# A change to a kernel

A Trainium2 kernel in raw Bass. Each change is traced through the code before it is run; then its result is given, and at the end why.

## The inputs

The reference program's inputs, by name, type and shape:

~~~text
L0_attn_inputs: float32 [4, 1024, 128]
L0_attn_nu_log: float32 [128]
L0_attn_theta_log: float32 [128]
L0_attn_B_re: float32 [128, 128]
L0_attn_B_im: float32 [128, 128]
L0_attn_C_re: float32 [128, 128]
L0_attn_C_im: float32 [128, 128]
L0_attn_D: float32 [128]
L0_attn_gamma_log: float32 [128]
L0_ffn_router_w: float32 [8, 128]
L0_ffn_router_b: float32 [8]
L0_ffn_w1: float32 [8, 1024, 128]
L0_ffn_b1: float32 [8, 1024]
L0_ffn_w2: float32 [8, 128, 512]
L0_ffn_b2: float32 [8, 128]
~~~

## The kernel

This version passes the check below. Parts that the changes do not touch are left out, as marked.

~~~python
from contextlib import ExitStack
import concourse.bass as bass
from concourse import mybir
FP32 = mybir.dt.float32
FP16 = mybir.dt.float16
I32 = mybir.dt.int32
ACT = mybir.ActivationFunctionType
ALU = mybir.AluOpType
AX = mybir.AxisListType.X
P = 128
BATCH, SEQ = 4, 1024
TOK = BATCH * SEQ
GT = SEQ // P
NE, HID, TOPK = 8, 512, 2
HB = HID // P
SLOT = 256
NTILE = TOPK * TOK // SLOT + NE - 1
REG = TOK + SLOT
ROWW = P + 2
WS = 16.0
OUTSIDE = 1 << 20
BIG = 3.0e38
TWO_PI = 6.283185307179586
PI = 3.14159274
LOG2_E, LN2_HIGH, LN2_LOW = 1.4426950408889634, 0.693359375, -2.12194440e-4
TWO_PI_PARTS = (6.28125, 0.0019350051879882812, 3.0199159819e-7)
EPS = 1e-5
BUFS = 2
STEP = 4
PEEL = 6
H0, H1 = 1, 1 + (NTILE - PEEL) // STEP
REST = PEEL + (H1 - H0) * STEP
HALF = SEQ // 2
CHUNK = 4
NC = SEQ // CHUNK
CQ = GT // CHUNK
TURNS = SEQ.bit_length() - 1
def macaron_block(nc, x, nu_log, theta_log, b_re, b_im, c_re_t, c_im_t, d_vec, gamma_log,
                  router_t, router_b, w1_t, b1_t, w2_t, b2, out):
    ctx = ExitStack()
    with ctx:
        def sb(name, shape, dt=FP32):
            return ctx.enter_context(nc.sbuf_tensor(name, shape, dt))
        def sem(name):
            return ctx.enter_context(nc.semaphore(name))
        rows_dram = [nc.dram_tensor(f"rows{f}", [NE * REG + SLOT, ROWW], FP32, kind="Internal").ap() for f in range(2)]
        y_dram = [nc.dram_tensor(f"y{f}", [TOPK * TOK, P], FP32, kind="Internal").ap() for f in range(2)]
        xres = sb("xres", [P, BATCH, GT, P])
        yin = sb("yin", [P, 2, TOPK, GT, P])
        xn = sb("xn", [P, 2, GT, P])
        xnt = sb("xnt", [P, 3, SEQ])
        rows = sb("rows", [P, TOPK, BATCH, GT, ROWW])
        bn = sb("bn", [P, GT, 6])
        mv = sb("mv", [P, 2, GT, 2])
# ... lines 55 to 58 left out
        ident = sb("ident", [P, P])
        ident16 = sb("ident16", [P, P], FP16)
        before = sb("before", [P, P], FP16)
        ones16 = sb("ones16", [P, P], FP16)
        w1h = sb("w1h", [P, NE * 2 * HID], FP16)
        w1l = sb("w1l", [P, NE * 2 * HID], FP16)
# ... lines 65 to 73 left out
        rev_f = sb("rev_f", [P, 2 * NE + NTILE])
        dest_i = sb("dest_i", [P, TOPK, BATCH, GT], I32)
        lg = sb("lg", [P, GT, NE])
        m1 = sb("m1", [P, GT])
# ... lines 78 to 87 left out
        den = sb("den", [P, GT])
        wk = sb("wk", [P, TOPK, GT])
        slotf = sb("slotf", [P, GT, NE])
        slot1 = sb("slot1", [P, GT])
        slot_i = sb("slot_i", [P, TOPK, 2, BATCH, GT], I32)
        cnt = sb("cnt", [P, NE])
        cnt_i = sb("cnt_i", [P, NE], I32)
# ... lines 95 to 101 left out
        toff_i = sb("toff_i", [P, 2, NTILE], I32)
        tex_i = sb("tex_i", [P, 2, NTILE], I32)
        pad_i = sb("pad_i", [P, 2, NE], I32)
        padrow = sb("padrow", [P, 2, ROWW])
        xt = sb("xt", [P, STEP, 2, ROWW])
        dest = sb("dest", [P, STEP, 2], I32)
        weight = sb("weight", [P, STEP, 2])
        xt_t = sb("xt_t", [P, BUFS, 2, SLOT], FP16)
        gate = sb("gate", [P, HB, SLOT])
        act = sb("act", [P, HB, SLOT])
        yout = sb("yout", [P, STEP, 2, P])
        b_pow = sb("b_pow", [P, 2, CHUNK, P])
        bt_pow = sb("bt_pow", [P, 2, CHUNK, P])
        c_pow = sb("c_pow", [P, 2, CHUNK + 1, P])
        k_lag = sb("k_lag", [P, CHUNK, P])
        diag_d = sb("diag_d", [P, P])
        vec = sb("vec", [P, 4])
        lam = sb("lam", [P, 4])
        double = sb("double", [P, TURNS])
        trig = sb("trig", [P, 8, TURNS])
        turns_i = sb("turns_i", [P, TURNS], I32)
        ex = sb("ex", [P, 3, 4])
        ex_i = sb("ex_i", [P, 2, 4], I32)
        radius = sb("radius", [P, 3])
        power = sb("power", [P, 4, CHUNK])
        ctab = sb("ctab", [P, NC])
        stab = sb("stab", [P, NC])
        states = sb("states", [P, 2, 2, NC + 1])
        b2b = yin[0:2, 0, :, :, :].rearrange("p k t d -> p k (t d)")
        b2h = yin[0:2, 1, :, :, :].rearrange("p k t d -> p k (t d)").bitcast(FP16)
        ge_hi, ge_lo = [b[:, :, :].rearrange("p j s -> p (j s)")[:, 0:NTILE * NE].rearrange("p (t e) -> p t e", e=NE)
                        for b in (gate, act)]
        gate_flat, act_flat = [b[:, :, :].rearrange("p j s -> p (j s)") for b in (gate, act)]
        rot = [gate_flat[:, i * NC:(i + 1) * NC] for i in range(4)]
        yre, yim = [act_flat[:, i * NC:(i + 1) * NC] for i in range(2)]
        scaled = [b[:, i * P:(i + 1) * P] for b in (gate_flat, act_flat) for i in range(2 * HID // P)]
        acth = sb("acth", [P, BUFS, HB, SLOT], FP16)
        actl = sb("actl", [P, BUFS, HB, SLOT], FP16)
        bank = [ctx.enter_context(nc.psum_tensor(f"bank{i}", [P, 512], FP32)) for i in range(8)]
        up_ps, y_ps, t_ps = bank[0:4], bank[4:6], bank[6:8]
        rows16 = rows[:, :, :, :, 0:P].bitcast(FP16)
        xt16 = xt[:, :, :, 0:P].bitcast(FP16)
        logit_ps, rank_ps = bank[2], bank[3]
        t16 = [t[:, :].bitcast(FP16) for t in t_ps]
        s_xin = [sem(f"s_xin{g}") for g in range(BATCH)]
        s_small = sem("s_small")
        s_w = [sem(f"s_w{i}") for i in range(2)]
        s_pool = sem("s_pool")
        s_b2 = sem("s_b2")
        s_const = sem("s_const")
        s_ones = sem("s_ones")
        s_wh = sem("s_wh")
        s_wl = sem("s_wl")
        s_b1u = sem("s_b1u")
        s_rstd = sem("s_rstd")
        s_xn = sem("s_xn")
        s_tr = sem("s_tr")
        s_xnt = sem("s_xnt")
        s_hi = sem("s_hi")
        s_low = sem("s_low")
        s_ypair = sem("s_ypair")
        s_logit = sem("s_logit")
        s_lg = sem("s_lg")
        s_dif = sem("s_dif")
        s_edif = sem("s_edif")
        s_oh = sem("s_oh")
        s_rank = sem("s_rank")
        s_slot = sem("s_slot")
        s_sent = sem("s_sent")
        s_cnt = sem("s_cnt")
        s_tab = sem("s_tab")
        s_pad = sem("s_pad")
        s_chain = sem("s_chain")
        s_xt = [sem(f"s_xt{i}") for i in range(STEP)]
        s_t = sem("s_t")
        s_xtt = sem("s_xtt")
        s_dest = sem("s_dest")
        s_bias = [sem(f"s_bias{i}") for i in range(STEP)]
        s_up = [sem(f"s_up{j}") for j in range(HB)]
        s_gate = [sem(f"s_gate{j}") for j in range(HB)]
        s_act = [sem(f"s_act{j}") for j in range(HB)]
        s_acth = [sem(f"s_acth{i}") for i in range(2)]
        s_actl = [sem(f"s_actl{i}") for i in range(2)]
        s_down = sem("s_down")
        s_yout = sem("s_yout")
        s_ygo = sem("s_ygo")
        s_xgo = sem("s_xgo")
        s_ysent = [sem(f"s_ysent{i}") for i in range(STEP)]
        s_yin = [sem(f"s_yin{i}") for i in range(2)]
        s_x1 = sem("s_x1")
        s_x1_pool = sem("s_x1_pool")
        s_row = sem("s_row")
        s_bpow = sem("s_bpow")
        s_btr = sem("s_btr")
        s_bt = sem("s_bt")
        s_bu = sem("s_bu")
        s_bud = sem("s_bud")
        s_prod = sem("s_prod")
        s_cx = sem("s_cx")
        s_x2 = sem("s_x2")
        s_x3 = sem("s_x3")
        s_out = sem("s_out")
        order = [("ffn", 0, g) for g in range(BATCH)]
        order += [("lru", 0, 0), ("lru", 0, 1)]
        for g in range(BATCH):
            order += [("ffn", 1, g)] + ([("lru", 0, g + 2)] if g + 2 < BATCH else [])
        number = {inst: n for n, inst in enumerate(order)}
        def xnt_of(n):
            kind, f, g = order[n]
            return g % 2 if kind == "lru" else 2
        def sent_before(f, tile):
            count = lambda n: (n - tile % STEP + STEP - 1) // STEP
            return f * count(NTILE) + count(tile)
        def added(n):
            if 0 < n < BATCH:
                return s_x1_pool, n
            return s_x1, 1 if n == 0 else n - BATCH + 2
        def wait(eng, semaphore, value):
            if not (isinstance(value, int) and value <= 0):
                eng.wait_ge(semaphore, value)
        def expert_tiles(eng, f, tile):
            def peeled(t):
                tile(t, t, lambda u: f * NTILE + t + u, lambda u, each: each * sent_before(f, t + u))
            for t in range(PEEL):
                peeled(t)
            with eng.Fori(H0, H1) as h:
                made = {}
                def value(step, const):
                    if (step, const) not in made:
                        made[step, const] = eng.snap(h * step + const)
                    return made[step, const]
                for t in range(PEEL, PEEL + STEP):
                    tile(t, value(STEP, t - STEP), lambda u: value(STEP, f * NTILE + t + u - STEP),
                         lambda u, each: value(each, each * (sent_before(f, t + u) - 1)))
            for t in range(REST, NTILE):
                peeled(t)
        block = ctx.enter_context(nc.Block())
        @block.sync
        def _(sp):
            small = [(rwt[:, :], router_t), (rbb[:, :], router_b.partition_broadcast(P)),
                     (b1g[:, :, :], b1_t), (b2b[:, 0, :], b2.partition_broadcast(2)),
                     (b_pow[:, 0, 0, :], b_re), (b_pow[:, 1, 0, :], b_im), (c_pow[:, 0, 0, :], c_re_t), (c_pow[:, 1, 0, :], c_im_t),
                     (vec[:, 0:1], nu_log), (vec[:, 1:2], theta_log), (vec[:, 3:4], d_vec), (vec[:, 2:3], gamma_log)]
            for g in range(BATCH):
                for c in range(2):
                    ts = slice(c * GT // 2, (c + 1) * GT // 2)
                    sp.dma_start(xres[:, g, ts, :], x[g].rearrange("(p t) d -> p t d", p=P)[:, ts, :])\
                        .then_inc(s_xin[g], 16)
                if g == 0:
                    for dst, src in small:
                        sp.dma_start(dst, src).then_inc(s_small, 16)
            for e in range(NE):
                if e >= 2:
                    sp.wait_ge(s_wl, 2 * (e - 1))
                sp.dma_start(wst[:, e % 2, 0:2 * HID], w1_t[:, e, :]).then_inc(s_w[e % 2], 16)
                sp.dma_start(wst[:, e % 2, 2 * HID:], w2_t[:, e, :]).then_inc(s_w[e % 2], 16)
            for f in range(2):
                sp.wait_ge(s_tab, f + 1)
                for e in range(NE):
                    row0 = sp.value_load(pad_i[0:1, f, e:e + 1], min_val=0, max_val=NE * REG - SLOT)
                    sp.dma_start(rows_dram[f][bass.ds(row0, SLOT), :].rearrange("(p r) w -> p r w", r=2),
                                 padrow[:, :, :]).then_inc(s_pad, 16)
                sp.dma_start(rows_dram[f][NE * REG:NE * REG + SLOT, :].rearrange("(p r) w -> p r w", r=2),
                             padrow[:, :, :]).then_inc(s_pad, 16)
                sp.wait_ge(s_sent, 16 * TOPK * BATCH * GT * (f + 1))
                sp.wait_ge(s_pad, 16 * (NE + 1) * (f + 1))
                def load(t, s, n, dma):
                    row0 = sp.value_load(toff_i[0:1, f, bass.ds(s, 1)], min_val=0, max_val=NE * REG)
                    wait(sp, s_t, n(1 - STEP))
                    wait(sp, s_dest, n(1 - STEP))
                    sp.dma_start(xt[:, t % STEP, :, :],
                                 rows_dram[f][bass.ds(row0, SLOT), :].rearrange("(p r) w -> p r w", r=2))\
                        .then_inc(s_xt[t % STEP], 16)
                    expert = sp.value_load(tex_i[0:1, f, bass.ds(s, 1)], min_val=0, max_val=NE - 1)
                    wait(sp, s_act[HB - 1], n(1 - STEP))
                    sp.dma_start(bias[:, t % STEP, :].unsqueeze(1), b1g[:, bass.ds(expert, 1), :])\
                        .then_inc(s_bias[t % STEP], 16)
                sp.wait_ge(s_b1u, 1)
                expert_tiles(sp, f, load)
                for t in range(NTILE - STEP, NTILE):
                    sp.wait_ge(s_ysent[t % STEP], 32 * (sent_before(f, t) + 1))
                for g in range(BATCH):
                    n = f * BATCH + g
                    if n >= 2:
                        sp.wait_ge(*added(n - 2))
                    for k in range(TOPK):
                        sp.dma_start(yin[:, n % 2, k, :, :],
                                     y_dram[f].rearrange("(k b p t) d -> k b p t d", k=TOPK, b=BATCH, p=P)[k, g])\
                            .then_inc(s_yin[n % 2], 16)
            for g in range(BATCH):
                sp.wait_ge(*added(BATCH + g))
                sp.dma_start(out[g].rearrange("(p t) d -> p t d", p=P), xres[:, g, :, :]).then_inc(s_out, 16)
            sp.wait_ge(s_out, 16 * BATCH)
        @block.gpsimd
        def _(pool):
            pool.memset(ident[:, :], 0.0).then_inc(s_pool, 1)
            pool.memset(before[:, :], 1.0).then_inc(s_pool, 1)
            pool.iota(rev_i[:, 0:NE], pattern=[[-1, NE]], base=NE, channel_multiplier=0).then_inc(s_pool, 1)
            pool.iota(rev_i[:, NE:2 * NE], pattern=[[REG, NE]], base=0, channel_multiplier=0).then_inc(s_pool, 1)
            pool.iota(rev_i[:, 2 * NE:], pattern=[[1, NTILE]], base=0, channel_multiplier=0).then_inc(s_pool, 1)
            pool.iota(dest_i[:, :, :, :], pattern=[[TOK, TOPK], [SEQ, BATCH], [1, GT]], base=0,
                      channel_multiplier=GT).then_inc(s_pool, 1)
            pool.wait_ge(s_pool, 2)
            pool.affine_select(out=ident[:, :], in_=ident[:, :], compare_op=ALU.not_equal, fill=1.0, base=0,
                               pattern=[[-1, P]], channel_multiplier=1).then_inc(s_pool, 1)
            pool.affine_select(out=before[:, :], in_=before[:, :], compare_op=ALU.is_gt, fill=0.0, base=0,
                               pattern=[[1, P]], channel_multiplier=-1).then_inc(s_pool, 1)
            pool.memset(ones16[:, :], 1.0).then_inc(s_pool, 1)
            for m in range(TURNS):
                ins = pool.memset(double[:, m:m + 1], float(1 << m))
            ins.then_inc(s_pool, 1)
            def send_rows(f, g):
                pool.wait_ge(s_slot, f * BATCH + g + 1)
                for k in range(TOPK):
                    if k > 0:
                        pool.wait_ge(s_row, f * BATCH + g + 1)
                    for t in range(GT):
                        pool.indirect_dma_start(
                            out=rows_dram[f], out_offset=bass.IndirectOffsetOnAxis(ap=slot_i[:, k, f, g, t:t + 1], axis=0),
                            in_=rows[:, k, g, t, :], in_offset=None).then_inc(s_sent, 16)
            last_row = pool.to_reg(TOPK * TOK - 1)
            def take_meta(t, n, dma):
                pool.wait_ge(s_xt[t % STEP], dma(STEP, 16))
                wait(pool, s_ysent[t % STEP], dma(0, 32))
                pool.sem_inc(s_xgo, 1)
                pool.tensor_copy(dest[:, t % STEP, :], xt[:, t % STEP, :, P])
                pool.tensor_copy(weight[:, t % STEP, :], xt[:, t % STEP, :, P + 1]).then_inc(s_dest, 1)
            def send_y(f, t, n):
                pool.wait_ge(s_yout, n(1))
                pool.sem_inc(s_ygo, 1)
                for r in range(2):
                    pool.indirect_dma_start(
                        out=y_dram[f],
                        out_offset=bass.IndirectOffsetOnAxis(ap=dest[:, t % STEP, r:r + 1], axis=0),
                        in_=yout[:, t % STEP, r, :], in_offset=None, bounds_check=last_row,
                        oob_is_err=False).then_inc(s_ysent[t % STEP], 16)
            def pair_outputs(f, g):
                n = f * BATCH + g
                pool.wait_ge(s_yin[n % 2], 16 * TOPK * (n // 2 + 1))
                pool.tensor_tensor(yin[:, n % 2, 0, :, :], yin[:, n % 2, 0, :, :], yin[:, n % 2, 1, :, :],
                                   ALU.add).then_inc(s_ypair, 1)
            def add_outputs(f, g):
                n = f * BATCH + g
                pool.wait_ge(s_ypair, n + 1)
                pool.tensor_tensor(xres[:, g, :, :], xres[:, g, :, :], yin[:, n % 2, 0, :, :], ALU.add)\
                    .then_inc(s_x1_pool, 1)
            for f in range(2):
                for g in range(BATCH):
                    send_rows(f, g)
                take_meta(0, lambda u: f * NTILE + u, lambda u, each: each * sent_before(f, u))
                def tile(t, s, n, dma):
                    if t + 1 < NTILE:
                        take_meta(t + 1, lambda u: n(u + 1), lambda u, each: dma(u + 1, each))
                    send_y(f, t, n)
                expert_tiles(pool, f, tile)
                for g in range(BATCH):
                    pair_outputs(f, g)
                    if f == 0 and g > 0:
                        add_outputs(f, g)
        @block.scalar
        def _(act_e):
            def normalise(n):
                kind, f, g = order[n]
                act_e.wait_ge(s_rstd, n + 1)
                if n >= 2:
                    act_e.wait_ge(s_tr, 2 * (n - 1))
                    kind2, f2, g2 = order[n - 2]
                    if kind2 == "ffn":
                        act_e.wait_ge(s_low, f2 * BATCH + g2 + 1)
                for t in range(GT):
                    ins = nc.scalar.activation(xn[:, n % 2, t, :], xres[:, g, t, :], ACT.Identity,
                                               scale=rstd[:, n % 2, t:t + 1], bias=shift[:, n % 2, t:t + 1])
                    if t % 4 == 3:
                        ins.then_inc(s_xn, 1)
            def transposed(n):
                kind, f, g = order[n]
                if kind == "ffn" and f * BATCH + g > 0:
                    act_e.wait_ge(s_logit, f * BATCH + g)
                if kind == "lru" and g >= 2:
                    act_e.wait_ge(s_cx, 2 * (g - 1))
                for c in range(2):
                    act_e.wait_ge(s_tr, 2 * n + c + 1)
                    nc.scalar.copy(xnt[:, xnt_of(n), c * HALF:(c + 1) * HALF], t_ps[c][:, :]).then_inc(s_xnt, 1)
            def high_part(f, g):
                n = number["ffn", f, g]
                act_e.wait_ge(s_xn, 2 * n + 2)
                if f > 0:
                    act_e.wait_ge(s_sent, 16 * TOPK * BATCH * GT)
                nc.scalar.copy(rows16[:, 0, g, :, 0:P], xn[:, n % 2, :, :]).then_inc(s_hi, 1)
            def rows_of(f, g):
                normalise(number["ffn", f, g])
                transposed(number["ffn", f, g])
                high_part(f, g)
            def table_for(function, n):
                nc.scalar.activation(unused[:, n:n + 1], ones8[:, 0:1], function)
            def second_row(f, g):
                act_e.wait_ge(s_low, f * BATCH + g + 1)
                nc.scalar.copy(rows16[:, 1, g, :, :], rows16[:, 0, g, :, :]).then_inc(s_row, 1)
            def exp_dif(f, g):
                q = f * BATCH + g
                act_e.wait_ge(s_dif, q + 1)
                nc.scalar.activation(edif[:, q % 2, :], dif[:, q % 2, :], ACT.Exp).then_inc(s_edif, 1)
            def weight_high(e):
                act_e.wait_ge(s_w[e % 2], 32 * (e // 2 + 1))
                nc.scalar.mul(w1h[:, e * 2 * HID:(e + 1) * 2 * HID], wst[:, e % 2, 0:2 * HID], WS).then_inc(s_wh, 1)
                nc.scalar.mul(w2h[:, e * HB * P:(e + 1) * HB * P], wst[:, e % 2, 2 * HID:], WS).then_inc(s_wh, 1)
            act_e.wait_ge(s_ones, 1)
            table_for(ACT.Exp, 0)
            rows_of(0, 0)
            for g in range(BATCH):
                if g + 1 < BATCH:
                    rows_of(0, g + 1)
                exp_dif(0, g)
                second_row(0, g)
                for e in (2 * g, 2 * g + 1):
                    weight_high(e)
            nc.scalar.mul(b2b[:, 1, :], b2b[:, 0, :], WS * WS).then_inc(s_b2, 1)
            act_e.wait_ge(s_b2, 1)
            nc.scalar.copy(b2h[:, 0, 0:NE * P], b2b[:, 1, :]).then_inc(s_b2, 1)
            act_e.wait_ge(s_b2, 2)
            nc.scalar.mul(b2h[:, 1, 0:NE * P], b2h[:, 0, 0:NE * P], ident[0:2, 0:1]).then_inc(s_b2, 1)
            def gates(t, j, n):
                act_e.wait_ge(s_up[j], n(1))
                nc.scalar.activation(gate[:, j, :], up_ps[j][:, 0:SLOT], ACT.Silu, scale=1.0 / WS,
                                     bias=bias[:, t % STEP, j:j + 1]).then_inc(s_gate[j], 1)
            def act_high(t, half, n):
                act_e.wait_ge(s_act[2 * half + 1], n(1))
                if half == 0:
                    wait(act_e, s_down, n(1 - BUFS))
                nc.scalar.copy(acth[:, t % BUFS, 2 * half:2 * half + 2, :],
                               act[:, 2 * half:2 * half + 2, :]).then_inc(s_acth[half], 1)
            def weighted(t, n, dma):
                act_e.wait_ge(s_dest, n(1))
                wait(act_e, s_ysent[t % STEP], dma(0, 32))
                act_e.wait_ge(s_down, n(1))
                for r in range(2):
                    ins = nc.scalar.mul(yout[:, t % STEP, r, :], y_ps[t % BUFS][:, r * P:(r + 1) * P],
                                        weight[:, t % STEP, r:r + 1])
                ins.then_inc(s_yout, 1)
            def tile(t, s, n, dma):
                act_e.wait_ge(s_bias[t % STEP], dma(STEP, 16))
                gates(t, 0, n)
                gates(t, 1, n)
                gates(t, 2, n)
                act_high(t, 0, n)
                gates(t, 3, n)
                act_high(t, 1, n)
                if t >= 1:
                    weighted(t - 1, lambda u: n(u - 1), lambda u, each: dma(u - 1, each))
            for f in range(2):
                if f > 0:
                    table_for(ACT.Exp, 2)
                    for i in range(2):
                        act_e.wait_ge(s_btr, i + 1)
                        nc.scalar.copy(bt_pow[:, i, :, :].rearrange("p k d -> p (k d)"), y_ps[i][:, :]).then_inc(s_bt, 1)
                    act_e.wait_ge(s_btr, 3)
                    nc.scalar.copy(k_lag[:, :, :].rearrange("p k d -> p (k d)"), up_ps[3][:, :]).then_inc(s_bt, 1)
                    for g in range(2):
                        normalise(number["lru", 0, g])
# ... lines 461 to 474 left out
        def _(dve):
            count = [0]
            def link(ins):
                count[0] += 1
                ins.then_inc(s_chain, 1)
                dve.wait_ge(s_chain, count[0])
            V = nc.vector
            def over_e(a):
                return a.unsqueeze(2).to_broadcast([P, GT, NE])
            def over_t(a):
                return a.unsqueeze(1).to_broadcast([P, GT, NE])
            V.memset(ones8[:, :], 1.0).then_inc(s_ones, 1)
            V.memset(seen[:, :, 0, :], 0.0)
            link(V.memset(padrow[:, :, :], 0.0))
            link(V.memset(padrow[:, :, P:P + 1], float(OUTSIDE)))
            dve.wait_ge(s_pool, 9)
            V.tensor_copy(ident16[:, :], ident[:, :]).then_inc(s_const, 1)
            link(V.tensor_copy(rev_f[:, :], rev_i[:, :]))
            for k in range(TOPK):
                for g in range(BATCH):
                    ins = V.tensor_copy(rows[:, k, g, :, P:P + 1],
                                        dest_i[:, k, g, :].unsqueeze(2))
            link(ins)
            def measure(n):
                kind, f, g = order[n]
                for t in range(GT):
                    ins = V.bn_stats(bn[:, t, :], xres[:, g, t, :])
                link(ins)
                for t in range(GT):
                    ins = V.bn_aggr(mv[:, n % 2, t, :], bn[:, t, :])
                link(ins)
# ... lines 506 to 521 left out
            def statistics(n):
                measure(n)
                scales(n, 1)
            def row_parts(f, g):
                n = number["ffn", f, g]
                dve.wait_ge(s_hi, f * BATCH + g + 1)
                V.tensor_tensor(rows16[:, 0, g, :, P:2 * P], xn[:, n % 2, :, :], rows16[:, 0, g, :, 0:P],
                                ALU.subtract).then_inc(s_low, 1)
            def pick(o, m):
                link(V.tensor_reduce(m[:, :], lg[:, :, :], AX, ALU.max))
                link(V.tensor_tensor(tmp8[:, :, :], lg[:, :, :], over_e(m[:, :]), ALU.is_ge))
                link(V.tensor_tensor(tmp8[:, :, :], tmp8[:, :, :], over_t(rev_f[:, 0:NE]), ALU.mult))
                link(V.tensor_reduce(rr[:, :], tmp8[:, :, :], AX, ALU.max))
                link(V.tensor_tensor(o[:, :, :], tmp8[:, :, :], over_e(rr[:, :]), ALU.is_equal))
            def choose(f, g):
                q = f * BATCH + g
                dve.wait_ge(s_logit, q + 1)
                link(V.tensor_tensor(lg[:, :, :], logit_ps[:, 0:GT * NE].rearrange("p (t e) -> p t e", e=NE),
                                     over_t(rbb[:, :]), ALU.add))
                pick(oh1, m1)
# ... lines 542 to 550 left out
            def weights_and_slots(f, g):
# ... lines 552 to 555 left out
                link(V.tensor_tensor(wk[:, 1, :], wk[:, 0, :], edif[:, q % 2, :], ALU.mult))
                for k in range(TOPK):
                    link(V.tensor_copy(rows[:, k, g, :, P + 1:P + 2], wk[:, k, :].unsqueeze(2)))
                dve.wait_ge(s_rank, q + 1)
                link(V.tensor_tensor(slotf[:, :, :], rank_ps[:, 0:GT * NE].rearrange("p (t e) -> p t e", e=NE),
# ... lines 561 to 568 left out
            def tile_table(f):
# ... lines 570 to 577 left out
                def grid(a):
                    return a.unsqueeze(1).to_broadcast([P, NTILE, NE])
                link(V.tensor_tensor(ge_hi[:, :, :], tiles.unsqueeze(2).to_broadcast([P, NTILE, NE]),
                                     grid(upto[:, :]), ALU.is_ge))
                link(V.tensor_reduce(tex[:, :], ge_hi[:, :, :], AX, ALU.add))
                link(V.tensor_tensor(ntile[:, :], upto[:, :], ntile[:, :], ALU.subtract))
                link(V.tensor_tensor(ge_lo[:, :, :], tiles.unsqueeze(2).to_broadcast([P, NTILE, NE]),
                                     grid(ntile[:, :]), ALU.is_ge))
                link(V.tensor_tensor(ge_lo[:, :, :], ge_lo[:, :, :], ge_hi[:, :, :], ALU.subtract))
# ... lines 587 to 598 left out
            def weight_low(e):
                for i, (hi, lo, a, b) in enumerate(((w1h, w1l, 0, 2 * HID), (w2h, w2l, 2 * HID, 2 * HID + HB * P))):
                    w = b - a
                    dve.wait_ge(s_wh, 2 * e + i + 1)
                    V.scalar_tensor_tensor(lo[:, e * w:(e + 1) * w], wst[:, e % 2, a:b], WS, hi[:, e * w:(e + 1) * w],
                                           ALU.mult, ALU.subtract).then_inc(s_wl, 1)
            def horner(acc, z, coefficients):
                link(V.tensor_scalar(acc, z, coefficients[0], None, ALU.mult))
                for c in coefficients[1:-1]:
                    link(V.scalar_tensor_tensor(acc, acc, c, z, ALU.add, ALU.mult))
                link(V.tensor_scalar(acc, acc, coefficients[-1], None, ALU.add))
# ... lines 610 to 625 left out
            def magnitudes():
                exponential(lam[:, 0:3], vec[:, 0:3], 3)
                link(V.tensor_scalar(lam[:, 0:1], lam[:, 0:1], -1.0, None, ALU.mult))
                exponential(radius[:, 0:1], lam[:, 0:1], 1)
                link(V.tensor_tensor(radius[:, 1:2], radius[:, 0:1], radius[:, 0:1], ALU.mult))
                link(V.tensor_tensor(radius[:, 2:3], radius[:, 1:2], radius[:, 1:2], ALU.mult))
                V.tensor_scalar(diag_d[:, :], ident[:, :], vec[:, 3:4], None, ALU.mult)
                for i in range(2):
                    V.tensor_scalar(b_pow[:, i, 0, :], b_pow[:, i, 0, :], lam[:, 2:3], None, ALU.mult)
                V.memset(states[:, :, :, 0:1], 0.0)
                link(V.tensor_scalar(c_pow[:, 1, 0, :], c_pow[:, 1, 0, :], -1.0, None, ALU.mult))
            def turns_of_angle():
                dve.wait_ge(s_pool, 10)
                link(V.tensor_scalar(angle, double[:, :], lam[:, 1:2], None, ALU.mult))
                link(V.tensor_scalar(turns_i[:, :], angle, 1.0 / TWO_PI, None, ALU.mult))
# ... lines 641 to 694 left out
            def turn_tables():
                V.memset(ctab[:, 0:1], 1.0)
                link(V.memset(stab[:, 0:1], 0.0))
                for m in range(NC.bit_length() - 1):
                    n, a = 1 << m, m + CHUNK.bit_length() - 1
                    c_n, s_n = c_all[:, a:a + 1], s_all[:, a:a + 1]
                    V.tensor_scalar(rot[0][:, 0:n], stab[:, 0:n], s_n, None, ALU.mult)
                    link(V.tensor_scalar(rot[1][:, 0:n], ctab[:, 0:n], s_n, None, ALU.mult))
                    V.scalar_tensor_tensor(ctab[:, n:2 * n], ctab[:, 0:n], c_n, rot[0][:, 0:n],
                                           ALU.mult, ALU.subtract)
                    link(V.scalar_tensor_tensor(stab[:, n:2 * n], stab[:, 0:n], c_n, rot[1][:, 0:n],
                                                ALU.mult, ALU.add))
            def add_outputs(f, g):
                n = f * BATCH + g
                if f == 0 and g > 0:
                    dve.wait_ge(*added(n))
                    return
                dve.wait_ge(s_ypair, n + 1)
                V.tensor_tensor(xres[:, g, :, :], xres[:, g, :, :], yin[:, n % 2, 0, :, :], ALU.add).then_inc(s_x1, 1)
                dve.wait_ge(*added(n))
            def recurrence(g):
                dve.wait_ge(s_bu, g + 1)
                w_re, w_im = [ps[:, 0:NC].rearrange("n (q p) -> n p q", q=CQ) for ps in up_ps[0:2]]
                by_chunk = lambda a: a.rearrange("n (p q) -> n p q", q=CQ)
                V.tensor_tensor(by_chunk(rot[0]), by_chunk(ctab[:, :]), w_re, ALU.mult)
                V.tensor_tensor(by_chunk(rot[1]), by_chunk(stab[:, :]), w_im, ALU.mult)
                V.tensor_tensor(by_chunk(rot[2]), by_chunk(ctab[:, :]), w_im, ALU.mult)
                V.tensor_tensor(by_chunk(rot[3]), by_chunk(stab[:, :]), w_re, ALU.mult).then_inc(s_bud, 1)
                dve.wait_ge(s_bud, g + 1)
                V.tensor_tensor(rot[0], rot[0], rot[1], ALU.add)
                link(V.tensor_tensor(rot[2], rot[2], rot[3], ALU.subtract))
                decay = radius[:, 2:3].to_broadcast([P, NC])
                V.tensor_tensor_scan(yre, decay, rot[0], 0.0, ALU.mult, ALU.add)
                link(V.tensor_tensor_scan(yim, decay, rot[2], 0.0, ALU.mult, ALU.add))
# ... lines 729 to 736 left out
            def add_recurrence(g):
                for c in range(2):
                    dve.wait_ge(s_cx, 2 * g + c + 1)
                    sl = xres[:, g, 4 * c:4 * c + 4, :].rearrange("p t d -> p (t d)")
                    ins = V.tensor_tensor(sl, sl, y_ps[c][:, :], ALU.add)
                ins.then_inc(s_x2, 1)
                dve.wait_ge(s_x2, g + 1)
            def first_statistics(g):
                dve.wait_ge(s_xin[g], 32)
                statistics(g)
# ... lines 747 to 755 left out
                    weight_low(2 * g - 2)
                weights_and_slots(0, g)
                if g > 0:
                    weight_low(2 * g - 1)
            tile_table(0)
            for e in (NE - 2, NE - 1):
                weight_low(e)
            dve.wait_ge(s_b2, 3)
            link(V.tensor_tensor(b2b[:, 0, :], b2b[:, 1, :], b2h[:, 0, 0:NE * P], ALU.subtract))
            V.scalar_tensor_tensor(b2p[:, :], b2b[:, 0, :], ident[0:2, 1:2], b2h[:, 1, 0:NE * P],
                                   ALU.mult, ALU.add).then_inc(s_b2, 1)
            magnitudes()
            turns_of_angle()
            def take_tile(t, n):
                dve.wait_ge(s_t, n(1))
                V.tensor_copy(xt_t[:, t % BUFS, :, :].rearrange("p a s -> p (a s)"),
                              t16[t % BUFS][:, 0:2 * SLOT]).then_inc(s_xtt, 1)
            def activate(t, j, n):
                wait(dve, s_actl[j // 2], n(0))
                dve.wait_ge(s_gate[j], n(1))
                V.scalar_tensor_tensor(act[:, j, :], up_ps[j][:, SLOT:], bias[:, t % STEP, HB + j:HB + j + 1],
                                       gate[:, j, :], ALU.add, ALU.mult).then_inc(s_act[j], 1)
            def act_low(t, half, n):
                dve.wait_ge(s_acth[half], n(1))
                h2 = slice(2 * half, 2 * half + 2)
                V.tensor_tensor(actl[:, t % BUFS, h2, :], act[:, h2, :], acth[:, t % BUFS, h2, :],
                                ALU.subtract).then_inc(s_actl[half], 1)
            def tile(t, s, n, dma):
                if t < NTILE - 1:
                    take_tile(t + 1, lambda u: n(u + 1))
                for j in range(3):
                    activate(t, j, n)
                act_low(t, 0, n)
                activate(t, 3, n)
                act_low(t, 1, n)
            for f in range(2):
                if f > 0:
                    power_matrices()
                    turn_tables()
                    for g in range(2):
                        add_outputs(0, g)
                        statistics(number["lru", 0, g])
                    add_outputs(0, 2)
                    measure(number["lru", 0, 2])
                    recurrence(0)
                    for g in range(BATCH):
                        ffn = number["ffn", 1, g]
                        add_recurrence(g)
                        measure(ffn)
                        scales(ffn, 2 if g + 2 < BATCH else 1)
                        if 0 < g < BATCH - 1:
                            weights_and_slots(1, g - 1)
                        if g + 1 < BATCH:
                            recurrence(g + 1)
                        if g == 0:
                            add_outputs(0, 3)
                            measure(number["lru", 0, 3])
                        row_parts(1, g)
                        choose(1, g)
                        if g >= BATCH - 2:
                            weights_and_slots(1, g)
                    tile_table(1)
                take_tile(0, lambda u: f * NTILE + u)
                expert_tiles(dve, f, tile)
            for g in range(BATCH):
                add_outputs(1, g)
        @block.tensor
        def _(pe):
            T = nc.tensor
            def transpose_rows(n):
                for c in range(2):
                    pe.wait_ge(s_xn, 2 * n + c + 1)
                    if n >= 1:
                        pe.wait_ge(s_xnt, 2 * (n - 1) + c + 1)
                    for j in range(4):
                        ins = T.transpose(t_ps[c][:, j * P:(j + 1) * P], xn[:, n % 2, 4 * c + j, :], ident[:, :])
                    ins.then_inc(s_tr, 1)
            def logits(f, g):
                n, q = number["ffn", f, g], f * BATCH + g
                pe.wait_ge(s_xnt, 2 * n + 2)
                if q >= 1:
                    pe.wait_ge(s_oh, q)
                for t in range(GT):
                    ins = T.matmul(logit_ps[:, t * NE:(t + 1) * NE], xnt[:, 2, t * P:(t + 1) * P], rwt[:, :],
                                   start=True, stop=True)
                ins.then_inc(s_logit, 1)
            def rank(f, g):
                q = f * BATCH + g
                pe.wait_ge(s_oh, q + 1)
                if q >= 1:
                    pe.wait_ge(s_slot, q)
                ranks = rank_ps[:, 0:GT * NE].rearrange("p (t e) -> p t e", e=NE)
                T.matmul(ranks, before[:, :], oh[:, q % 2, :, :], start=True, stop=False)
                for t in range(GT - 1):
                    m = GT - 1 - t
                    T.matmul(ranks[:, t + 1:, :], ones16[:, :],
                             oh[:, q % 2, t, :].unsqueeze(1).to_broadcast([P, m, NE]), start=False, stop=False)
                T.matmul(ranks, ones16[:, :], seen[:, f, g, :].unsqueeze(1).to_broadcast([P, GT, NE]),
                         start=False, stop=True).then_inc(s_rank, 1)
                if g == BATCH - 1:
                    pe.wait_ge(s_lg, q + 1)
                    pe.wait_ge(s_slot, q + 1)
                    T.matmul(rank_ps[:, 128:128 + NE], ones16[:, :], seen[:, f, BATCH, :],
                             start=True, stop=True).then_inc(s_cnt, 1)
            pe.wait_ge(s_const, 1)
            transpose_rows(0)
            pe.wait_ge(s_small, 16 * 12)
            for g in range(BATCH):
                logits(0, g)
                if g + 1 < BATCH:
                    transpose_rows(g + 1)
                rank(0, g)
            def lru_matrices():
                pe.wait_ge(s_bpow, 1)
                pe.wait_ge(s_yout, NTILE)
                for i in range(2):
                    for k in range(CHUNK):
                        ins = T.transpose(y_ps[i][:, k * P:(k + 1) * P], b_pow[:, i, k, :], ident[:, :])
                    ins.then_inc(s_btr, 1)
                for k in range(CHUNK):
                    o = up_ps[3][:, k * P:(k + 1) * P]
                    if k == 0:
                        T.matmul(o, ident[:, :], diag_d[:, :], start=True, stop=False)
                    T.matmul(o, b_pow[:, 0, 0, :], c_pow[:, 0, k, :], start=(k > 0), stop=False)
                    ins = T.matmul(o, b_pow[:, 1, 0, :], c_pow[:, 1, k, :], start=False, stop=True)
                ins.then_inc(s_btr, 1)
            def bu(g):
                n = number["lru", 0, g]
                pe.wait_ge(s_xnt, 2 * n + 2)
                if g > 0:
                    pe.wait_ge(s_bud, g)
                tokens = xnt[:, xnt_of(n), :].rearrange("d (q j p) -> d j q p", q=CQ, j=CHUNK)
                for i in range(2):
                    for j in range(CHUNK):
                        ins = T.matmul(up_ps[i][:, 0:NC], bt_pow[:, i, CHUNK - 1 - j, :], tokens[:, j, :, :],
                                       start=(j == 0), stop=(j == CHUNK - 1))
                ins.then_inc(s_bu, 1)
            def cx(g, from_tokens):
                if from_tokens and g > 0:
                    pe.wait_ge(s_x2, g)
                if not from_tokens:
                    pe.wait_ge(s_prod, g + 1)
                for q in range(CQ):
                    for j in range(CHUNK):
                        o = y_ps[q][:, j * P:(j + 1) * P]
                        if from_tokens:
                            for i in range(j + 1):
                                t = q * CHUNK + i
                                T.matmul(o, xnt[:, g % 2, t * P:(t + 1) * P], k_lag[:, j - i, :],
                                         start=(j == 0 and i == 0), stop=False)
                        else:
                            for i in range(2):
                                ins = T.matmul(o, states[:, g % 2, i, q:q + CQ * (P - 1) + 1:CQ],
                                               c_pow[:, i, j + 1, :], start=False,
                                               stop=(j == CHUNK - 1 and i == 1))
                    if not from_tokens:
                        ins.then_inc(s_cx, 1)
            def transpose_tile(t, n, landed):
                pe.wait_ge(s_xt[t % STEP], landed)
                for a in range(2):
                    for r in range(2):
                        ins = T.transpose(t16[t % BUFS][:, (2 * a + r) * P:(2 * a + r + 1) * P],
                                          xt16[:, t % STEP, r, a * P:(a + 1) * P], ident16[:, :])
                ins.then_inc(s_t, 1)
            def expert_of(f, s):
                return nc.values_load(tex_i[0:1, f, bass.ds(s, 1)], engines=[mybir.EngineType.PE], min_val=0,
                                      max_val=NE - 1,
                                      skip_runtime_bounds_check_because="VectorE made the table's experts: "
                                      "0 .. NE, and at most NE - 1")
            def up(e_reg, t, n):
                for j in range(HB):
                    for half in range(2):
                        at = pe.snap(e_reg * (2 * HID) + (half * HID + j * P))
                        if t == 0 and j == 0 and half == 0:
                            pe.wait_ge(s_xtt, n(1))
                        if half == 0:
                            wait(pe, s_act[j], n(0))
                        o = up_ps[j][:, half * SLOT:(half + 1) * SLOT]
                        T.matmul(o, w1h[:, bass.ds(at, P)], xt_t[:, t % BUFS, 0, :], start=True, stop=False)
                        T.matmul(o, w1h[:, bass.ds(at, P)], xt_t[:, t % BUFS, 1, :], start=False, stop=False)
                        ins = T.matmul(o, w1l[:, bass.ds(at, P)], xt_t[:, t % BUFS, 0, :], start=False, stop=True)
                    ins.then_inc(s_up[j], 1)
            def down(e_reg, t, n):
                at = [pe.snap(e_reg * (HB * P) + c * P) for c in range(HB)]
                bias_at = pe.snap(e_reg * P)
                pe.wait_ge(s_actl[1], n(1))
                for r in range(2):
                    o = y_ps[t % BUFS][:, r * P:(r + 1) * P]
                    rs = slice(r * P, (r + 1) * P)
                    T.matmul(o, ones16[0:2, :], b2p[:, bass.ds(bias_at, P)], start=True, stop=False)
                    for c in range(HB):
                        T.matmul(o, acth[:, t % BUFS, c, rs], w2h[:, bass.ds(at[c], P)], start=False, stop=False)
                        T.matmul(o, acth[:, t % BUFS, c, rs], w2l[:, bass.ds(at[c], P)], start=False, stop=False)
                        ins = T.matmul(o, actl[:, t % BUFS, c, rs], w2h[:, bass.ds(at[c], P)], start=False,
                                       stop=(c == HB - 1))
                ins.then_inc(s_down, 1)
            def tile(f, t, s, n, dma, kept):
                if t < NTILE - 1:
                    transpose_tile(t + 1, lambda u: n(u + 1), dma(1 + STEP, 16))
                e_reg = expert_of(f, s)
                up(e_reg, t, n)
                if t >= 1:
                    last = kept["expert"] if t - 1 in kept else expert_of(f, s - 1)
                    down(last, t - 1, lambda u: n(u - 1))
                kept.clear()
                kept[t] = True
                kept["expert"] = e_reg
            for f in range(2):
                b = f * NTILE
                if f > 0:
                    lru_matrices()
                    transpose_rows(number["lru", 0, 0])
                    pe.wait_ge(s_bt, 2)
                    bu(0)
                    transpose_rows(number["lru", 0, 1])
                    pe.wait_ge(s_bt, 3)
                    cx(0, True)
                    cx(0, False)
                    for g in range(BATCH):
                        if g + 1 < BATCH:
                            bu(g + 1)
                            cx(g + 1, True)
                        transpose_rows(number["ffn", 1, g])
                        logits(1, g)
                        if g + 2 < BATCH:
                            transpose_rows(number["lru", 0, g + 2])
                        if g + 1 < BATCH:
                            cx(g + 1, False)
                        rank(1, g)
                else:
                    pe.wait_ge(s_wl, 2 * NE)
                    pe.wait_ge(s_b2, 4)
                pe.wait_ge(s_tab, f + 1)
                transpose_tile(0, lambda u: b + u, 16 * (sent_before(f, 0) + 1))
                kept = {}
                def run(t, s, n, dma):
                    if t in (PEEL, REST):
                        kept.clear()
                    tile(f, t, s, n, dma, kept)
                expert_tiles(pe, f, run)
                down(expert_of(f, NTILE - 1), NTILE - 1, lambda u: b + NTILE - 1 + u)
def _laid_out(inputs):
    import numpy as np
    a = {k.replace("L0_", ""): np.asarray(v) for k, v in inputs.items()}
    col = lambda v: v.reshape(P, 1)
    row = lambda v: v.reshape(-1)
    return [
        ("x", a["attn_inputs"]), ("nu_log", col(a["attn_nu_log"])), ("theta_log", col(a["attn_theta_log"])),
        ("b_re", a["attn_B_re"]), ("b_im", a["attn_B_im"]),
        ("c_re_t", a["attn_C_re"].T), ("c_im_t", a["attn_C_im"].T),
        ("d_vec", col(a["attn_D"])), ("gamma_log", col(a["attn_gamma_log"])),
        ("router_t", a["ffn_router_w"].T), ("router_b", row(a["ffn_router_b"])),
        ("w1_t", a["ffn_w1"].transpose(2, 0, 1)),
        ("b1_t", a["ffn_b1"].reshape(NE, 2 * HB, P).transpose(2, 0, 1)),
        ("w2_t", a["ffn_w2"].reshape(NE, P, HB, P).transpose(3, 0, 2, 1).reshape(P, NE, HB * P)),
        ("b2", row(a["ffn_b2"])),
    ]
def kernel(**inputs):
    import numpy as np
    import concourse.bacc as bacc
    from concourse import mybir as mb
    from concourse.bass_utils import run_bass_kernel_spmd
    nc = bacc.Bacc("TRN2", target_bir_lowering=False, num_devices=1)
    arrays, args = {}, []
    for name, a in _laid_out(inputs):
        a = np.ascontiguousarray(a)
        arrays[f"in_{name}"] = a
        args.append(nc.dram_tensor(f"in_{name}", a.shape, mb.dt.from_np(a.dtype), kind="ExternalInput").ap())
    args.append(nc.dram_tensor("out_0", (BATCH, SEQ, P), mb.dt.float32, kind="ExternalOutput").ap())
    macaron_block(nc, *args)
    result = run_bass_kernel_spmd(nc, [arrays], core_ids=[0])
    return result.results[0]["out_0"]
~~~

## The check

Each version is built for the chip and then run in the instruction-level simulator with its race detector on. The run must end, and the outputs must be finite and agree with the reference within bounds. A version can fail by a data race, a semaphore race, a deadlock, NaN or inf, wrong values, a read of memory that it has not written, or a refusal by the build. The simulator fills memory that was never written with NaN and refuses most reads of bytes that still belong to an earlier tile.

## Change 1, to the kernel above

~~~diff
--- before.py
+++ after.py
@@ -822,6 +822,10 @@
         @block.tensor
         def _(pe):
             T = nc.tensor
+            def wake(bank, n):
+                for _ in range(n):
+                    T.matmul(bank[:, :], ident16[:, :], ones16[:, :].unsqueeze(1).to_broadcast([P, 4, P]),
+                             start=True, stop=True)
             def transpose_rows(n):
                 for c in range(2):
                     pe.wait_ge(s_xn, 2 * n + c + 1)
@@ -858,6 +862,8 @@
                     T.matmul(rank_ps[:, 128:128 + NE], ones16[:, :], seen[:, f, BATCH, :],
                              start=True, stop=True).then_inc(s_cnt, 1)
             pe.wait_ge(s_const, 1)
+            pe.wait_ge(s_pool, 9)
+            wake(y_ps[0], 20)
             transpose_rows(0)
             pe.wait_ge(s_small, 16 * 12)
             for g in range(BATCH):
@@ -964,6 +970,8 @@
                 b = f * NTILE
                 if f > 0:
                     lru_matrices()
+                    pe.wait_ge(s_x1, 1)
+                    wake(logit_ps, 14)
                     transpose_rows(number["lru", 0, 0])
                     pe.wait_ge(s_bt, 2)
                     bu(0)
@@ -975,6 +983,9 @@
                         if g + 1 < BATCH:
                             bu(g + 1)
                             cx(g + 1, True)
+                        if g == BATCH - 1:
+                            pe.wait_ge(s_bud, BATCH)
+                            wake(up_ps[1], 18)
                         transpose_rows(number["ffn", 1, g])
                         logits(1, g)
                         if g + 2 < BATCH:
@@ -986,6 +997,8 @@
                     pe.wait_ge(s_wl, 2 * NE)
                     pe.wait_ge(s_b2, 4)
                 pe.wait_ge(s_tab, f + 1)
+                pe.wait_ge(s_sent, 16 * (TOPK * BATCH * GT * (f + 1) - 4))
+                wake(y_ps[1], 20)
                 transpose_tile(0, lambda u: b + u, 16 * (sent_before(f, 0) + 1))
                 kept = {}
                 def run(t, s, n, dma):
~~~

### Trace

1. The diff, hunk by hunk.
 - New helper `wake(bank, n)`: n matmuls, stationary `ident16`, moving `ones16` broadcast to [P,4,P], output a whole PSUM bank, `start=True, stop=True`.
 - Prologue: PE waits `s_pool` 9, then runs 20 matmuls into `y_ps[0]` (bank 4).
 - Phase f=1, after `lru_matrices()`: waits `s_x1` 1, then 14 into `logit_ps` (bank 2, also `up_ps[2]`).
 - Loop g == 3: waits `s_bud` 4, then 18 into `up_ps[1]` (bank 1).
 - Both phases after `s_tab`: waits `s_sent` at 16*(64*(f+1)-4), then 20 into `y_ps[1]` (bank 5).

2. Operands. The stationary is fp16 [128,128] and the moving operand is fp16 with 4*128 = 512 columns by a zero step. The output is 512 fp32 = 2 KiB, exactly one bank. A step-0 moving operand already appears in `rank`. Both inputs are in SBUF and the output is in PSUM, so shapes and memories are legal. Values are finite: identity times ones.

3. Who writes the inputs first? Pool's `s_pool` increments: two memsets (2), four iotas (6), two affine_selects (8), `ones16` (9), last `double` memset (10). VectorE waits `s_pool` 9 before `ident16`, whose copy increments `s_const`; PE waits `s_const` 1. Both inputs are therefore written before the first wake, even without the added wait. Nothing rewrites them in the printed lines.

4. Wake into bank 4. No engine has touched `y_ps[0]` yet; its next writer is `down` of tile 0 with `start=True` on the same engine, and `weighted` reads only after `s_down`. MATMULs complete in program order, so the stale ones are overwritten first.

5. Wake into bank 2. Can VectorE or ScalarE still be reading `up_ps[2]` of tile NTILE-1? `lru_matrices` waits `s_yout` NTILE. That needs `weighted` of the last tile, which waits `s_down`, which follows `pe.wait_ge(s_actl[1], n(1))`. `act_low(t,1)` waits `s_acth[1]`, which waits `s_act[3]`, later than `activate(t,2)` on a strict FIFO queue; that in turn waited `s_gate[2]`. Both readers are finished. The next writer, `logits(1, 0)`, starts afresh.

6. Can the `s_x1` wait hang? Its first increment is VectorE's `add_outputs(0, 0)`, behind `power_matrices` and `turn_tables` (the former partly left out). The next PE item, `transpose_rows(number["lru",0,0])`, already needs `s_xn` from `normalise`, which needs `statistics` after that same add. So the wait asks for nothing new. VectorE alone increments `s_x1`, and 1 is met by the first increment.

7. Wake into bank 1 at g=3. Increments of `s_bud` come one per `recurrence`, the fourth from `recurrence(3)` in VectorE's g=2 trip. PE in its own g=2 trip runs `bu(3)`, and `cx(3, False)` waits `s_prod` 4, so 4 is already passed at g=3. The `w_im` reads precede the incrementing instruction on VectorE's queue; `bu` trusts the same value for the same bank. Later `up(j=1)` writes with `start=True`. This one is clean.

8. Wake into bank 5. For f=0 the bank is unused. For f=1 its last readers are `add_recurrence(3)` on VectorE, which precedes `tile_table(1)` and so `s_tab` 2, and ScalarE's `bt_pow` copy, covered by `s_bt` 3. The data side is ordered. The increment of `s_tab` is in left-out lines, but the printed waits use f+1.

9. Now the wait itself: `pe.wait_ge(s_sent, 16 * (TOPK * BATCH * GT * (f + 1) - 4))`. TOPK*BATCH*GT = 64, so f=0 waits 960 of 1024 and f=1 waits 1984 of 2048. Which increments can meet 960? `send_rows` issues 8 indirect DMAs per (g, k), each `.then_inc(s_sent, 16)`. Between them Pool waits only `s_slot` and `s_row`; it never waits on `s_sent`. All 64 may be outstanding together.

10. Are those completions ordered by sharing the Pool queue? The Trainium skill, on DMA, says that two DMAs through one engine are not ordered in completion, nothing orders DMAs across the 16 engines, and in-flight DMAs sharing a semaphore let a later one's increments fill an earlier one's count. So any 60 of the 64, or a mix of partial counts, can reach 960. For f=1, the first 64 are closed by ScalarE's `16 * TOPK * BATCH * GT` wait before new rows are made, yet 1984 again leaves 60 of the next 64 unspecified.

11. Does an existing wait have this form? `s_sent` elsewhere is waited at the full 1024*(f+1). `s_xin[g]` is waited at 32 of 32, `s_small` at all 12, `s_pad` at all 9 per phase. `s_w`, `s_xt`, `s_bias`, `s_ysent` and `s_yin` gate the next increment behind consumption of the last. The new wait is the only one that stops inside a batch of unordered DMAs. It guards no data, so values stay right, but it is a wait that different increments can meet.

12. Does it hang? 960 is below the 1024 that SP needs before any tile load, so progress is unaffected.

13. Weighing. Bank contents, operands, initial writes and liveness all close. The remaining fault is the partial `s_sent` wait, met first in phase 0 before tile 0, present on every schedule as an ambiguity. The doubt is whether the detector takes DMAs of one Pool queue as completing in order. The forecast is a semaphore race on `s_sent`.

Verdict before the run: it fails with a semaphore race (chance of passing: 32 in 100).

### Result

The version failed with a semaphore race.

~~~text
SemaphoreRace: PE (I-4664) waits for semaphore $128 s_sent >= 960, which can be met by Pool (I-1202) (incremented it to 16), Pool (I-1205) (incremented it to 32), Pool (I-1208) (incremented it to 48), Pool (I-1211) (incremented it to 64), Pool (I-1214) (incremented it to 80), Pool (I-1217) (incremented it to 96), Pool (I-1220) (incremented it to 112), Pool (I-1223) (incremented it to 128), Pool (I-1227) (incremented it to 144), Pool (I-1230) (incremented it to 160), Pool (I-1233) (incremented it to 176), Pool (I-1236) (incremented it to 192), Pool (I-1239) (incremented it to 208), Pool (I-1242) (incremented it to 224), Pool (I-1245) (incremented it to 240), Pool (I-1248) (incremented it to 256), Pool (I-1252) (incremented it to 272), Pool (I-1255) (incremented it to 288), Pool (I-1258) (incremented it to 304), Pool (I-1261) (incremented it to 320), Pool (I-1264) (incremented it to 336), 
~~~

## Trying a fix

Steps 9 to 11 found this fault: PE (I-4664) waiting `s_sent` >= 960 is their partial wait, and the Pool list, cut after 336, is their indirect DMAs. This repair counts the whole batch, 1024 then 2048; the one line serves both phases.

~~~diff
--- before.py
+++ after.py
@@ -998,5 +998,5 @@
                     pe.wait_ge(s_b2, 4)
                 pe.wait_ge(s_tab, f + 1)
-                pe.wait_ge(s_sent, 16 * (TOPK * BATCH * GT * (f + 1) - 4))
+                pe.wait_ge(s_sent, 16 * TOPK * BATCH * GT * (f + 1))
                 wake(y_ps[1], 20)
                 transpose_tile(0, lambda u: b + u, 16 * (sent_before(f, 0) + 1))
~~~

At 1024 and 2048 every DMA of the batch is counted, as in the wait SP already makes. Phase 1's sends come after PE's own `logits(1, 0)`, so they are ordered after the phase 0 wait. The wake still precedes `transpose_tile(0)`, whose load needs the same count, so no new deadlock arises. The remaining risk is a second fault in the other wakes, whose bank orders and counts hold as traced. Chance of passing: 92 in 100.

The patched version passed the check.

The run shows no race at the full counts in either phase, and all four wakes stand, as far as the simulator goes; the patched version was not run on a chip. The printed message names only the phase 0 wait for 960; that 1984 had the same fault comes from the code. The order of phase 1's sends after `logits(1, 0)` passes through the increment of `s_slot`, which is in left-out lines. The patch cures the fault. It gives up the head start of 64 increments, four DMAs' worth: in each phase the wake before the tile loop now begins only when all the sends have completed, on the same `s_sent` count as SP's wait.

## Why change 1 failed

The message supplies the deciding rule: different increments must not be able to meet one wait. The Trainium skill on DMA supplies the lack of completion order. Before the change, SP waited on `s_sent` for 1024*(f+1) and ScalarE, in phase 1, for 1024. The increments that those waits do not count are ordered after the wait or after the increments that it counts. At 960 or 1984 the 64 uncounted increments of the phase can belong to any of its DMAs, and they are ordered after neither.

On a chip an early pass would only move the `wake` matmuls in time, since `s_tab` and `s_xt` still stand before the work that uses the rows; only the checker objects.

The trace in hindsight. Steps 9 and 10 decided it. Recounted, 60*16 = 960, 124*16 = 1984 and the tenth `s_pool` increment all hold. Three asides are inexact, and none bears on the verdict. Step 6 calls `power_matrices` partly left out, but none of its definition is printed. Step 7 says `bu` trusts the same value of `s_bud`, but `bu(g)` waits for g, at most 3, so only the semaphore and the form of the wait are the same. Step 11 says that `s_sent` is elsewhere waited at 1024*(f+1), but ScalarE's wait in `high_part` is for 1024 with f = 1; it is safe because phase 1's sends are ordered after the increments that it counts.

Step 5 rested partly on the call of `weighted` for the last tile, which is in left-out lines, step 6 on the left-out increment of `s_rstd`, step 7 on that of `s_prod` and step 8 on that of `s_tab`. The result settles the doubt in step 13 for this wait: in judging it, the checker does not take the increments of `s_sent` by DMAs of one Pool queue as landing in order. The pass of the patched version, with all four wake sites kept, agrees with steps 2 to 8 on bank contents and liveness as far as the simulator goes.

To carry over. When a wait is added on a semaphore that many in-flight DMAs share, check that every increment it does not count is ordered after the wait or after the increments that it counts. The full count of what can be in flight satisfies this; a value a few DMAs short does not when nothing orders those DMAs, even if the wait only paces work and guards no data.
